# A change to a kernel

A Trainium2 kernel in raw Bass. Each change is traced through the code before it is run; then its result is given, and at the end why.

## The inputs

From the reference program:

~~~python
kernel_name = 'mk_perceiver_d2_seqx_r8_e2ea0e'
~~~

The reference program's inputs, by name, type and shape:

~~~text
x: float32 [8, 32, 128]
ctx_1024: float32 [8, 512, 128]
mask_BxS2_bk0: bool [8, 512]
L0_xattn_Wq: float32 [128, 128]
L0_xattn_bq: float32 [128]
L0_xattn_Wkv: float32 [256, 128]
L0_xattn_bkv: float32 [256]
L0_xattn_qn_w: float32 [8]
L0_xattn_qn_b: float32 [8]
L0_xattn_kn_w: float32 [8]
L0_xattn_kn_b: float32 [8]
L0_xattn_Wo: float32 [128, 128]
L0_xattn_bo: float32 [128]
L0_attn_qkv_w: float32 [3072, 128]
L0_attn_qn_w: float32 [64]
L0_attn_qn_b: float32 [64]
L0_attn_kn_w: float32 [64]
L0_attn_kn_b: float32 [64]
L0_attn_sinks: float32 [16]
L0_attn_proj_w: float32 [128, 1024]
L0_attn_proj_b: float32 [128]
L0_ffn_Wg: float32 [128, 8]
L0_ffn_W1: float32 [8, 128, 512]
L0_ffn_b1: float32 [8, 512]
L0_ffn_W2: float32 [8, 512, 128]
L0_ffn_b2: float32 [8, 128]
L0_ffn_Ws1: float32 [128, 512]
L0_ffn_bs1: float32 [512]
L0_ffn_Ws2: float32 [512, 128]
L0_ffn_bs2: float32 [128]
L1_xattn_W_ih: float32 [512, 256]
L1_xattn_W_hh: float32 [512, 128]
L1_xattn_b_ih: float32 [512]
L1_xattn_b_hh: float32 [512]
L1_xattn_Wq: float32 [128, 128]
L1_xattn_Wout: float32 [128, 256]
L1_xattn_b_out: float32 [128]
L1_attn_in_proj_w: float32 [4, 128, 512]
L1_attn_conv_w: float32 [4, 256, 4]
L1_attn_conv_b: float32 [4, 256]
L1_attn_x_proj_w: float32 [4, 256, 40]
L1_attn_dt_proj_w: float32 [4, 8, 256]
L1_attn_dt_proj_b: float32 [4, 256]
L1_attn_A_log: float32 [4, 256, 16]
L1_attn_D: float32 [4, 256]
L1_attn_out_proj_w: float32 [4, 256, 128]
L1_attn_ln_w: float32 [4, 128]
L1_attn_ln_b: float32 [4, 128]
L1_ffn_gate_W: float32 [8, 128]
L1_ffn_gate_b: float32 [8]
L1_ffn_wi_W: float32 [512, 128]
L1_ffn_wi_b: float32 [512]
L1_ffn_wo_W: float32 [128, 512]
L1_ffn_wo_b: float32 [128]
L1_ffn_lora_A: float32 [8, 4, 128]
L1_ffn_lora_B: float32 [8, 512, 4]
~~~

## The kernel

This version passes the check below. Parts that the changes do not touch are left out, as marked.

~~~python
import math
from contextlib import ExitStack
import concourse.bass as bass
import numpy as np
from concourse import mybir
ALU = mybir.AluOpType
ACT = mybir.ActivationFunctionType
AX = mybir.AxisListType.X
F32 = mybir.dt.float32
BF16 = mybir.dt.bfloat16
F16 = mybir.dt.float16
U32 = mybir.dt.uint32
U8 = mybir.dt.uint8
REDUCE = bass.bass_isa.ReduceOp
P = 128
B, S, D = 8, 32, 128
SK = 512
TOK = B * S
NJ = TOK // P
BT = B // NJ
# ... lines 21 to 26 left out
E, F = 8, 512
FC = F // P
ML, MI, MN, MR, MK = 4, 256, 16, 8, 4
MC = MI // P
# ... lines 31 to 38 left out
C_ID, C_CB8, C_BLK8, C_CB64, C_BLK64, C_ROT, C_COS, C_SIN, C_CAUSAL, C_HM, C_HM16, C_IOTA, C_NEG = np.cumsum(
    [0, P, P, P, P, P, P, S, S, S, 4, 16, 8]).tolist()
C_END = C_NEG + B * KC
V_NAMES = [("bq", 1), ("bk", 1), ("bv", 1), ("qw", 1), ("qb", 1), ("kw", 1), ("kb", 1), ("aqw", 1), ("aqb", 1),
           ("akw", 1), ("akb", 1), ("sink", AH), ("b1", E * FC), ("bs1", FC), ("bih", 4), ("bhh", 4),
           ("bout", 1), ("convw", ML * MC * MK), ("convb", ML * MC), ("dtb", ML * MC), ("mD", ML * MC),
           ("alog", ML * MC * MN), ("wib", FC)]
# ... lines 46 to 50 left out
def shape_constants():
    p = np.arange(P)
    c = np.zeros((P, C_END), np.float32)
    c[:, C_ID:C_ID + P] = np.eye(P)
# ... lines 55 to 76 left out
def pat(t, dims, off=0):
    return bass.AP(tensor=t.tensor, offset=t.offset + off, ap=[list(t.ap[0])] + [list(d) for d in dims])
class Steps:
    def __init__(self, eng, sem):
        self.eng, self.sem, self.n, self.base = eng, sem, 0, 0
    def __call__(self, ins):
        self.mark(ins)
        self.sync()
    def mark(self, ins):
        ins.then_inc(self.sem, 1)
        self.n += 1
    def sync(self):
        self.eng.wait_ge(self.sem, self.base + self.n)
def build(nc, arr, out, upto=99):
    with ExitStack() as ctx:
        def sb(name, shape, dt=F32):
            return ctx.enter_context(nc.sbuf_tensor(name, shape, dt))
        sem = {}
# ... lines 95 to 97 left out
        cst = sb("cst", [P, C_END])
# ... lines 99 to 101 left out
        ident = cst[:, C_ID:C_ID + P]
# ... lines 103 to 182 left out
        NG = 4
        NT = MN // NG * MC
        m_in = w1[:, 0:ML * 2 * MI]
        m_x = wqkv[:, 1600:1600 + ML * MC * 2 * MN]
# ... lines 187 to 191 left out
        biasT = sb("m_biasT", [2 * ML * MC, P])
# ... lines 193 to 195 left out
        upad = sb("upad", [P, 2, MC, BT, S + MK - 1])
        m_xT = [oT[:, i * P:(i + 1) * P] for i in range(2)]
        aneg = sb("aneg", [P, ML * MC * MN])
        bct = sb("bct", [P, 2, 2 * MN])
        m_ys = xnT
        consts = sb("m_consts", [P, 4])
        two, shifts, one = consts[:, 0:1], (consts[:, 1:2], consts[:, 2:3]), consts[:, 3:4]
# ... lines 203 to 211 left out
        m_eu, m_lu, m_sg, m_sz, m_abs, m_ln, m_inv, m_zp, m_zz, m_a1, m_a2 = [slot(11 + i // 2, i % 2) for i in range(10)] + [slot(11, 0)]
# ... lines 213 to 216 left out
        psum = ctx.enter_context(nc.psum_tensor("bank", [P, 8 * BANK], F32))
        bank = [psum[:, i * BANK:(i + 1) * BANK] for i in range(8)]
# ... lines 219 to 233 left out
        sems("d_late", "d_ssm", "m_turns", "m_comp", "m_wdt", "m_setup",
             "m_xt", "m_xp", "m_uz", "m_up", "m_uc", "m_sig", "m_uu", "m_p", "m_bcs", "m_inv",
             "m_zp", "m_sq", "m_a1", "m_delta", "m_dt", "m_duT", "m_dg", "m_da", "m_dA", "m_dbu", "m_scan",
# ... lines 237 to 240 left out
        SETUP = ML * MC * (MK + 1) + 3 + 6
# ... lines 242 to 245 left out
        def lstm_loop(engine, half, steps=None):
# ... lines 247 to 271 left out
        def over_pair(t):
            return pat(t, [[0, 2], [1, TOK]])
        @block.sync
        def _(sp):
            sp.dma_start(x_in[:, :, :], arr["x"].rearrange("(j p) d -> p j d", p=P)).then_inc(sem["d_x"], 16)
            sp.dma_start(cst[:, :], arr["cst"]).then_inc(sem["d_par"], 16)
# ... lines 278 to 289 left out
            m_proj = arr["mw"][:, ML * 2 * MI:ML * 2 * MI + ML * MC * (6 * MN + MR)].rearrange("p (n k) -> p n k", n=ML * MC)
            sp.dma_start(m_dt.rearrange("p (n k) -> p n k", n=ML * MC), m_proj[:, :, 6 * MN:]).then_inc(sem["d_ssm"], 16)
# ... lines 292 to 294 left out
            sp.dma_start(m_x.rearrange("p (n k) -> p n k", n=ML * MC), m_proj[:, :, 0:2 * MN]).then_inc(sem["d_late"], 16)
            sp.wait_ge(sem["f_y"], E + 1)
            sp.dma_start(m_in, arr["mw"][:, 0:ML * 2 * MI]).then_inc(sem["d_late"], 16)
            sp.wait_ge(sem["l_gxps"], 4)
            sp.dma_start(m_out, arr["mw"][:, ML * 2 * MI + ML * MC * (6 * MN + MR):]).then_inc(sem["d_late"], 16)
# ... lines 300 to 303 left out
        def _(pool):
# ... lines 305 to 320 left out
            pool.tensor_tensor(xbias[:, :, :], x_in[:, :, :], pat(r("bo"), [[0, NJ], [1, D]]), ALU.add) \
# ... lines 322 to 324 left out
            pool.tensor_tensor(wqk, wqk, pat(wmean[:, :], [[1, 2 * AH], [0, AD]]), ALU.subtract) \
# ... lines 326 to 334 left out
            pool.tensor_tensor(xbias[:, :, :], xres[:, :, :], pat(r("projb"), [[0, NJ], [1, D]]), ALU.add) \
# ... lines 336 to 345 left out
            pool.tensor_tensor(facc[:, :, :], xres[:, :, :], pat(T[:, 15, :], [[0, NJ], [1, D]]), ALU.add) \
# ... lines 347 to 349 left out
            pool.tensor_scalar(neg[:, :], cst[:, C_NEG:C_NEG + BH * KC], 1.0, 0.0, ALU.mult, ALU.add) \
                .then_inc(sem["l_zero"], 1)
            for n in range(ML * MC):
                pool.tensor_scalar(diagd[:, n * P:(n + 1) * P], ident, v("mD", n), 0.0, ALU.mult, ALU.add) \
                    .then_inc(sem["m_setup"], 1)
                for k in range(MK):
                    at = (n * MK + k) * P
                    pool.tensor_scalar(diagc[:, at:at + P], ident, v("convw", n * MK + k), 0.0, ALU.mult, ALU.add) \
                        .then_inc(sem["m_setup"], 1)
            pool.memset(upad[:, :, :, :, :], 0.0).then_inc(sem["m_setup"], 1)
            pool.wait_ge(sem["x_res"], 4)
            for t in decay:
                pool.memset(t.rearrange("p (n s) -> p n s", s=S)[:, :, 0], 0.0).then_inc(sem["m_setup"], 1)
            pool.tensor_scalar(aneg[:, :], aneg[:, :], -1.0, 0.0, ALU.mult, ALU.add).then_inc(sem["m_setup"], 1)
            def tile(c, i):
                return decay[c % 2][:, i * 512:(i + 1) * 512].rearrange("p (n b s) -> p n b s", b=BT, s=S)[:, :, :, 1:]
            pool.wait_ge(sem["m_setup"], SETUP)
            for c in range(2 * ML):
                l, s = divmod(c, 2)
                pool.wait_ge(sem["m_bcs"], c + 1)
                for ng in range(MN // NG):
# ... lines 371 to 377 stand in the diff
                                       pat(aneg[:, :], [[1, NG], [0, BT], [0, S - 1]], (l * MC + ch) * MN + ng * NG),
                                       ALU.mult).then_inc(sem["m_da"], 1)
        @block.scalar
        def _(act):
            step = Steps(act, sem["act_step"])
            act.dma_start(vec[:, :], arr["vec"]).then_inc(sem["d_par"], 16)
            act.dma_start(mask8[:, :], bass.AP(tensor=arr["mask"].tensor, offset=0, ap=[[0, P], [1, B * SK]])) \
               .then_inc(sem["d_mask"], 16)
            act.dma_start(rows[:, :], arr["rows"]).then_inc(sem["d_rows"], 16)
            act.dma_start(wqkv[:, :], arr["qkvT"]).then_inc(sem["d_attn"], 16)
            act.dma_start(projT[:, :], arr["projT"]).then_inc(sem["d_attn"], 16)
            def ln_rstd(n):
                act.wait_ge(sem["ln_var"], n + 1)
                step(act.activation(lnv[:, :], mv[:, :, 1], ACT.Ln, bias=eps5[:, :]))
                act.activation(rs[:, :], lnv[:, :], ACT.Exp, scale=-0.5).then_inc(sem["ln_rstd"], 1)
            act.preload_act_table_set("natural_log_exp_and_others")
            act.wait_ge(sem["eps_ready"], 2)
            act.wait_ge(sem["d_par"], 48)
            act.activation(aneg[:, :], v("alog", 0, ML * MC * MN), ACT.Exp).then_inc(sem["m_setup"], 1)
            ln_rstd(0)
            def k_square(s):
# ... lines 399 to 404 left out
                bias = xw[:, 2 * D:2 * D + 1] if s == 0 else xw[:, 2 * D + 1:2 * D + 2]
                act.activation(T[:, CENTRED[s % 3], 0:w], bank[p][:, 0:w], ACT.Identity, bias=bias)
                act.activation(T[:, 2 + p, 0:w], bank[p][:, 0:w], ACT.Square, bias=bias).then_inc(sem["k_sq"], 1)
            def k_rstd(s):
                w, p = (TOK if s == 0 else SK), s % 2
                act.wait_ge(sem["k_var"], s + 1)
                step(act.activation(T[:, 4 + p, 0:w], bank[2 + p][:, 0:w], ACT.Ln, bias=eps6[:, :]))
                if s >= 2:
                    act.wait_ge(sem["k_hat"], s - 1)
                act.activation(T[:, 6 + p, 0:w], T[:, 4 + p, 0:w], ACT.Exp, scale=-0.5).then_inc(sem["k_rstd"], 1)
# ... lines 415 to 419 left out
            def x_exp(i):
# ... lines 421 to 423 left out
                act.activation(T[:, 2 + i % 2, :], T[:, i % 2, :], ACT.Exp, bias=xneg[:, i:i + 1],
                               accum_out=xz[:, i:i + 1]).then_inc(sem["x_exp"], 1)
            def x_copy_pt(i):
# ... lines 427 to 429 left out
                act.activation(T[:, 6 + i % 2, :], bank[2 + i % 2][:, :], ACT.Copy).then_inc(sem["x_pt"], 1)
# ... lines 431 to 441 left out
            def a_rstd(m):
                act.wait_ge(sem["a_var"], m + 1)
                step(act.activation(T[:, 2 + m % 2, :], bank[2 + m % 2][:, :], ACT.Ln, bias=eps5[:, :]))
                if m >= 2:
                    act.wait_ge(sem["a_z0"], m - 1)
                act.activation(T[:, 4 + m % 2, :], T[:, 2 + m % 2, :], ACT.Exp, scale=-0.5).then_inc(sem["a_rstd"], 1)
            def a_vev(n):
                act.wait_ge(sem["a_vproj"], n + 1)
                act.activation(avals[:, n // 2, (n % 2) * 512:(n % 2) * 512 + 512], bank[4 + n][:, :], ACT.Copy) \
# ... lines 451 to 456 left out
            for j in range(NJ):
                act.wait_ge(sem["a_sub"], j + 1)
                act.activation(T[:, 4 + j, :], T[:, 2 + j, :], ACT.Exp)
                act.activation(asink[:, j, :], asink[:, j, :], ACT.Exp).then_inc(sem["a_exp"], 1)
                for n in ((0,), (1, 2, 3))[j]:
                    a_vev(n)
            for j in range(NJ):
                act.wait_ge(sem["a_pv"], j + 1)
                for half in range(2 - j):
                    act.activation(T[:, 8 + 2 * j + half, :], bank[2 + 2 * j + half][:, :], ACT.Copy) \
                       .then_inc(sem["a_oT"], 1)
            def l_high(i):
                act.wait_ge(sem["l_kv"], i + 1)
                at = i // 2 * SK
                act.activation((vs if i % 2 else ks)[0][:, at:at + SK], bank[6 + i % 2][:, :], ACT.Identity,
                               scale=lscale[:, i % 2:i % 2 + 1]).then_inc(sem["l_hi"], 1)
            ln_rstd(2)
            act.wait_ge(sem["m_turns"], 1)
            for k in range(2):
                act.activation(xpd[:, k * 512:(k + 1) * 512], bank[2 + k][0:MR, :], ACT.Copy).then_inc(sem["m_wdt"], 1)
            act.activation(biasT[:, :], bank[4][0:2 * ML * MC, 0:P], ACT.Copy).then_inc(sem["m_wdt"], 1)
            for l in range(ML):
                act.wait_ge(sem["m_comp"], l + 1)
                act.activation(wdt[l], bank[2 + l][:, :], ACT.Copy).then_inc(sem["m_wdt"], 1)
            act.wait_ge(sem["f_sub"], 1)
            act.activation(lg[:, :, :], lg[:, :, :], ACT.Exp).then_inc(sem["f_exp"], 1)
            act.preload_act_table_set("silu_and_others")
            for e in range(E + 1):
                for q in range(2):
# ... lines 486 to 488 left out
                    for fc in (2 * q, 2 * q + 1):
                        half = slice((fc % 2) * TOK, (fc % 2) * TOK + TOK)
                        bias = v("b1", e * FC + fc) if e < E else v("bs1", fc)
                        ins = act.activation(T[:, 2 * (e % 2) + q, half], bank[2 * (e % 2) + q][:, half], ACT.Silu,
                                             bias=bias)
                    ins.then_inc(sem["f_act"], 1)
                if e == 1:
                    act.wait_ge(sem["l_w"], 4)
                    act.wait_ge(sem["l_scale"], 1)
                    act.activation(lsp[:, 0, :], lw[:, 4 * D:13 * D], ACT.Identity, scale=lscale[:, 2:3]) \
# ... lines 499 to 505 left out
            def to_time(first):
                at = first.ap[1][0]
                return pat(first, [[1, B], [at, S]])
            for g in range(4):
                act.wait_ge(sem["l_gxps"], g + 1)
                share = bank[g][:, 0:TOK].rearrange("p (b t) -> p b t", b=B)
                for to in (gx32[:, 0:1, g * B:(g + 1) * B], gx[:, 0:1, 0, g, :]):
                    ins = act.activation(to_time(to), share, ACT.Identity, bias=gbias[:, g:g + 1],
                                         scale=lgx[:, g // 3:g // 3 + 1])
                ins.then_inc(sem["l_gx"], 1)
            act.preload_act_table_set("exp_and_others")
            def half(main=None, out=None, gates=None):
# ... lines 518 to 524 left out
                if gates:
                    g, t = gates
                    act.wait_ge(sem["g_ps"], nth(g, t))
                    act.activation(gact[:, g, :], bank[GATES[g]][:, 0:4 * BH], ACT.Tanh, scale=lgate[:, :]) \
                       .then_inc(sem["g_act"], 1)
                if main:
                    g, t = main
                    act.wait_ge(sem["s_sum"], nth(g, t))
                    act.activation(esp[:, g, 0, :], ssum[:, g, :], ACT.Exp, scale=lexp[:, :]) \
                       .then_inc(sem["e_hi"], 1)
                    act.activation(e32[:, g, :], ssum[:, g, :], ACT.Exp, scale=lexp[:, :]) \
                       .then_inc(sem["e_32"], 1)
                if gates:
                    g, t = gates
                    act.wait_ge(sem["c_new"], nth(g, t))
                    act.activation(tanhc[:, g, :], c2[:, g, :], ACT.Tanh, scale=0.5).then_inc(sem["c_tanh"], 1)
            act.wait_ge(sem["l_zero"], L_ZEROED)
            lstm_loop(act, half)
            act.preload_act_table_set("natural_log_exp_and_others")
            ln_rstd(4)
            act.wait_ge(sem["m_setup"], SETUP)
            def rstd(c):
                s = c % 2
                act.wait_ge(sem["ln_var"], LN_LAST + 2 + c)
                step(act.activation(lnv[:, s:s + 1], mv[:, s, 1:2], ACT.Ln, bias=eps5[:, :]))
                act.activation(rs[:, s:s + 1], lnv[:, s:s + 1], ACT.Exp, scale=-0.5).then_inc(sem["ln_rstd"], 1)
            def decays(c, first, end):
                for i in range(first, end):
                    act.wait_ge(sem["m_da"], c * NT + i + 1)
                    seqs = decay[c % 2][:, i * 512:(i + 1) * 512].rearrange("p (n s) -> p n s", s=S)[:, :, 1:]
                    act.activation(seqs, seqs, ACT.Exp).then_inc(sem["m_dA"], 1)
# ... lines 556 to 583 stand in the diff
                act.activation(bank[6][:, 0:TOK], m_zz, ACT.Square, bias=shifts[1]).then_inc(sem["m_sq"], 1)
# ... lines 585 to 600 stand in the diff
            ln_rstd(LN_LAST + 1 + 2 * ML)
            act.wait_ge(sem["f_sub"], 2)
            act.activation(lg[:, :, :], lg[:, :, :], ACT.Exp).then_inc(sem["f_exp"], 1)
            for fc in range(FC):
                half = slice((fc % 2) * TOK, (fc % 2) * TOK + TOK)
                act.wait_ge(sem["r_h"], fc + 1)
                act.activation(T[:, fc // 2, half], bank[fc][:, 0:TOK], ACT.Relu, bias=v("wib", fc)) \
                   .then_inc(sem["r_act"], 1)
        @block.vector
        def _(dve):
            step = Steps(dve, sem["dve_step"])
            dve.memset(eps5[:, :], 1e-5).then_inc(sem["eps_ready"], 1)
            dve.memset(eps6[:, :], 1e-6).then_inc(sem["eps_ready"], 1)
            def layernorm(n, src, affine=None):
                for j in range(NJ):
                    step.mark(dve.bn_stats(bn[:, j, :], src[:, j, :]))
                step.sync()
                for j in range(NJ):
                    ins = dve.bn_aggr(mv[:, j, :], bn[:, j, :])
                    if j < NJ - 1:
                        step.mark(ins)
                ins.then_inc(sem["ln_var"], 1)
                if affine is not None:
                    dve.wait_ge(sem["ln_var"], n + 1)
                    step.sync()
                    for j in range(NJ):
                        step.mark(dve.scalar_tensor_tensor(out=xn[:, j, :], in0=src[:, j, :], scalar=mv[:, j, 0:1],
# ... lines 628 to 654 left out
            def v_evac(b):
                dve.wait_ge(sem["v_proj"], b + 1)
                dve.tensor_copy(pat(vx[:, b * KC, :], [[1, SK]]), bank[4 + b % 2][:, :]).then_inc(sem["v_evac"], 1)
            def q_blocks(first):
# ... lines 659 to 661 left out
                for h in (first, first + 1):
                    ins = dve.tensor_scalar(qblk[:, h // 4, :, h % 4, :], T[:, 10, 0:TOK].rearrange("p (b s) -> p b s", b=B),
                                            cst[:, C_HM16 + h:C_HM16 + h + 1], None, ALU.mult)
# ... lines 665 to 692 left out
            def x_heads(b):
# ... lines 694 to 696 left out
                step(dve.tensor_tensor(T[:, 8, 0:P].rearrange("p (h q) -> p h q", h=4),
                                       o[:, 0:P].rearrange("p (h q) -> p h q", h=4),
                                       pat(cst[:, C_HM:C_HM + 4], [[1, 4], [0, S]]), ALU.mult))
                dve.tensor_reduce(oT[:, b * S:(b + 1) * S], pat(T[:, 8, :], [[1, S], [S, 4]]), AX, ALU.add) \
                   .then_inc(sem["x_oT"], 1)
            def l_size(to, of):
                step.mark(dve.tensor_reduce(to, of, AX, ALU.max, apply_absolute_value=True))
# ... lines 704 to 727 left out
            cos = pat(cst[:, C_COS:C_COS + S], [[0, 2 * B], [1, S]])
            sin = pat(cst[:, C_SIN:C_SIN + S], [[0, 2 * B], [1, S]])
# ... lines 730 to 738 left out
            def a_rope(m):
# ... lines 740 to 743 left out
                step.mark(dve.tensor_tensor(by_time(T[:, 10 + p, :]), by_time(T[:, 8 + p, :]), cos, ALU.mult))
# ... lines 745 to 759 left out
            def over_keys(t):
                return pat(t, [[1, AH], [0, S]])
            for j in range(NJ):
                dve.wait_ge(sem["a_score"], j + 1)
                for odd in range(2):
                    step.mark(dve.scalar_tensor_tensor(
                        out=pat(T[:, j, :], [[2 * S, AH // 2], [1, S]], odd * S),
                        in0=bank[j + 2 * odd][:, 0:AH // 2 * S].rearrange("p (h k) -> p h k", k=S), scalar=AD ** -0.5,
                        in1=pat(cst[:, C_CAUSAL:C_CAUSAL + S], [[0, AH // 2], [1, S]]), op0=ALU.mult, op1=ALU.add))
# ... lines 769 to 771 left out
                step.mark(dve.tensor_tensor(asink[:, j, :], v("sink", 0, AH), am[:, j, :], ALU.subtract))
# ... lines 773 to 775 left out
            for j in range(NJ):
# ... lines 777 to 782 left out
                for b in range(BT):
# ... lines 784 to 794 left out
            def over_experts(t):
                return pat(t, [[1, NJ], [0, E]])
            def gate_softmax():
# ... lines 798 to 804 left out
                for j in range(NJ):
                    step.mark(dve.max(m8[:, j, :], lg[:, j, :]))
                step.sync()
                for j in range(NJ):
                    step.mark(dve.max_index(i8[:, j, :], m8[:, j, :], lg[:, j, :]))
# ... lines 810 to 818 left out
            def l_scales():
                dve.wait_ge(sem["l_max"], 1)
                step.mark(dve.tensor_scalar(lpow[:, 0:1], lall[:, 1:2], lall[:, 0:1], float(P), ALU.mult, ALU.mult))
                step.mark(dve.tensor_scalar(lpow[:, 1:2], lall[:, 2:3], lall[:, 0:1], float(P), ALU.mult, ALU.mult))
                step(dve.tensor_copy(lpow[:, 2:3], lall[:, 3:4]))
                step(dve.tensor_scalar(lpow[:, :], lpow[:, :], 1e-20, None, ALU.max))
                step(dve.tensor_tensor(lpow[:, :].bitcast(U32), lpow[:, :].bitcast(U32),
                                       pat(expo[:, :].bitcast(U32), [[0, 3]]), ALU.bitwise_and))
                step(dve.tensor_scalar(linv[:, :], lpow[:, :], 2.0 ** -14, None, ALU.mult))
                step(dve.reciprocal(lscale[:, :], linv[:, :]))
                step.mark(dve.tensor_copy(ones[:, :], pat(lscale[:, 1:2], [[0, P]])))
                step.mark(dve.tensor_scalar(lexp[:, :], linv[:, 0:1], 0.5 / UNIT, None, ALU.mult))
                step(dve.memset(m1[:, :], 0.0))
                step.mark(dve.tensor_scalar(m1[LIFTED:LIFTED + 1, :], pat(lscale[LIFTED:LIFTED + 1, 0:1], [[0, 2]]),
                                            2.0 * UNIT * math.log(E_LIFT), None, ALU.mult))
                step.mark(dve.tensor_scalar(lgate[:, :], linv[:, 2:3], 0.5 / UNIT, None, ALU.mult))
                step.mark(dve.tensor_scalar(loh[:, :], linv[:, 2:3], 1.0 / UNIT, None, ALU.mult))
                for k in range(2):
                    step.mark(dve.tensor_scalar(lgx[:, k:k + 1], lscale[:, 2:3], UNIT * (k + 1), None, ALU.mult))
                step.mark(dve.tensor_tensor(gbias[:, :], v("bih", 0, 4), v("bhh", 0, 4), ALU.add))
                step.sync()
                step.mark(dve.tensor_scalar(gbias[:, 0:3], gbias[:, 0:3], lgx[:, 0:1], None, ALU.mult))
# ... lines 841 to 843 left out
            iota = cst[:, C_IOTA:C_IOTA + E]
# ... lines 845 to 850 left out
            step(dve.tensor_tensor(gw[:, :, :], m8[:, :, 0:2], pat(gm[:, :], [[1, NJ], [0, 2]]), ALU.mult))
            for j in range(NJ):
                for k in range(2):
                    step.mark(dve.tensor_scalar(cw[:, k, j, :], iota, i8f[:, j, k:k + 1], gw[:, j, k:k + 1],
# ... lines 855 to 886 left out
            def parts(t, n, k):
                return pat(t, [[1, n], [n, k]])
            for g in range(4):
# ... lines 890 to 892 left out
                step.mark(dve.tensor_tensor(mid, whole, high, ALU.subtract))
                step(dve.tensor_tensor(rest, whole, high, ALU.subtract))
                dve.tensor_tensor(low, rest, mid, ALU.subtract).then_inc(sem["l_gxlow"], 1)
            def half(main=None, out=None, gates=None):
                if out:
# ... lines 898 to 900 left out
                    step.mark(dve.tensor_tensor(opre[:, g, :], opre[:, g, :], rz[:, g, :], ALU.mult))
# ... lines 902 to 915 left out
                if main:
# ... lines 917 to 920 left out
                    dve.tensor_reduce(ssum[:, g, :], pat(bank[1][:, 0:1], [[1, BH * KC], [BANK, 2], [BH * KC, 2]]),
                                      mybir.AxisListType.XY, ALU.add).then_inc(sem["s_sum"], 1)
                if gates:
# ... lines 924 to 926 left out
                    step.mark(dve.scalar_tensor_tensor(out=fc2[:, g, :], in0=f, scalar=1.0, in1=c2[:, g, :],
                                                       op0=ALU.add, op1=ALU.mult))
                    step.mark(dve.scalar_tensor_tensor(out=ig[:, g, :], in0=i, scalar=1.0, in1=gg,
# ... lines 930 to 933 left out
                    step.mark(dve.tensor_scalar(o1[:, g, :], o, 1.0, UNIT, ALU.add, ALU.mult))
# ... lines 935 to 946 left out
                if main:
                    g, t = main
                    dve.wait_ge(sem["oh_ps"], nth(g, t))
                    step.mark(dve.tensor_scalar(oh[:, g, :], bank[5][:, 0:BH], loh[:, :], v("bout"), ALU.mult, ALU.add))
                    dve.wait_ge(sem["z_ps"], nth(g, t))
                    step(dve.tensor_reduce(zs[:, g, :], pat(bank[4][:, 0:1], [[KC, BH], [BH * KC, 2], [1, KC]]),
                                           mybir.AxisListType.XY, ALU.add))
                    step(dve.reciprocal(rz[:, g, :], zs[:, g, :]))
            for t, x in ((two, 2.0), (shifts[0], SHIFTS[0]), (shifts[1], SHIFTS[1]), (one, 1.0)):
# ... lines 956 to 962 left out
            def scan(q, i):
                n = q * NT + i
                dve.wait_ge(sem["m_dbu"], n + 1)
                dve.wait_ge(sem["m_dA"], n + 1)
                at = slice(i * 512, (i + 1) * 512)
                dve.tensor_tensor_scan(out=hid[q % 2][:, at], data0=decay[q % 2][:, at], data1=bank[i % 4][:, :],
                                       initial=0.0, op0=ALU.mult, op1=ALU.add).then_inc(sem["m_scan"], 1)
            def read_out(q, first, end):
                for n in range(first, end):
                    hT = bank[n // 2 % 4][:, n % 2 * TOK:(n % 2 + 1) * TOK]
                    c_n = bct[:, q % 2, MN + n:MN + n + 1]
                    dve.wait_ge(sem["m_ht"], q * MN // 2 + n // 2 + 1)
                    if n < 2:
                        ins = dve.tensor_scalar(cacc[n], hT, c_n, None, ALU.mult)
                    else:
                        dve.wait_ge(sem["m_cc"], q * MN + n - 1)
                        ins = dve.scalar_tensor_tensor(out=cacc[n % 2], in0=hT, scalar=c_n, in1=cacc[n % 2],
                                                       op0=ALU.mult, op1=ALU.add)
                    ins.then_inc(sem["m_cc"], 1)
            def gate(c):
                dve.wait_ge(sem["m_y"], c + 1)
                dve.tensor_tensor(m_ys[:, :], bank[4][:, 0:TOK], m_gate_z[c % 2], ALU.mult).then_inc(sem["m_g"], 1)
            def residual(c):
                l, s = divmod(c, 2)
                res, off = bank[6][:, 0:D], bank[6][:, D:2 * D]
                dve.wait_ge(sem["m_o"], c + 1)
                step(dve.tensor_tensor(res, xn[:, s, :], bank[5][:, 0:D], ALU.add))
                step(dve.bn_stats(bn[:, s, :], res))
                dve.bn_aggr(mv[:, s, :], bn[:, s, :]).then_inc(sem["ln_var"], 1)
                dve.wait_ge(sem["ln_var"], LN_LAST + 2 + c)
                step.mark(dve.scalar_tensor_tensor(out=off, in0=res, scalar=mv[:, s, 0:1], in1=r("lnw", l * D, D),
                                                   op0=ALU.subtract, op1=ALU.mult))
            def normalised(c):
                l, s = divmod(c, 2)
                dve.wait_ge(sem["ln_rstd"], LN_LAST + 2 + c)
                step.sync()
# ... lines 999 to 1008 stand in the diff
                dve.scalar_tensor_tensor(out=m_zp, in0=bank[7][:, TOK:2 * TOK], scalar=LEAD, in1=m_inv,
                                         op0=ALU.mult, op1=ALU.mult).then_inc(sem["m_zp"], 1)
            def first_factor(c):
                dve.wait_ge(sem["m_sq"], 2 * c + 1)
                dve.wait_ge(sem["m_zp"], c + 1)
                dve.scalar_tensor_tensor(out=m_a1, in0=bank[5][:, 0:TOK], scalar=PLUS[0], in1=m_zp,
                                         op0=ALU.add, op1=ALU.mult).then_inc(sem["m_a1"], 1)
            def steps_of_time(c):
                dve.wait_ge(sem["m_sq"], 2 * c + 2)
                dve.wait_ge(sem["m_a1"], c + 1)
                step(dve.scalar_tensor_tensor(out=m_a2, in0=bank[6][:, 0:TOK], scalar=PLUS[1], in1=m_a1,
                                              op0=ALU.add, op1=ALU.mult))
                dve.scalar_tensor_tensor(out=delta, in0=bank[4][:, 0:TOK], scalar=0.0, in1=m_a2,
                                         op0=ALU.max, op1=ALU.add).then_inc(sem["m_delta"], 1)
                dve.wait_ge(sem["m_delta"], 2 * c + 1)
                dve.tensor_tensor(du, delta, m_gate_u[c % 2], ALU.mult).then_inc(sem["m_delta"], 1)
            gated_u(0)
            gated_z(0)
            ratio(0)
            first_factor(0)
            steps_of_time(0)
            for q in range(2 * ML):
                c = q + 1 if q + 1 < 2 * ML else None
                scan(q, 0)
                if q:
                    gate(q - 1)
                scan(q, 1)
                if q:
                    residual(q - 1)
# ... lines 1038 to 1056 stand in the diff
            dve.wait_ge(sem["ln_xn"], LN_LAST + 1 + 2 * ML)
            step(dve.tensor_tensor(xres[:, :, :], xres[:, :, :], xn[:, :, :], ALU.add))
            layernorm(LN_LAST + 1 + 2 * ML, xres)
            step(dve.tensor_tensor(facc[:, :, :], xres[:, :, :], pat(r("wob"), [[0, NJ], [1, D]]), ALU.add))
            dve.wait_ge(sem["r_gate"], 1)
            step(dve.tensor_tensor(lg[:, :, :], bank[6][:, 0:NJ * E].rearrange("p (j e) -> p j e", j=NJ),
                                   pat(r("gateb", 0, E), [[0, NJ], [1, E]]), ALU.add))
            gate_softmax()
            for j in range(NJ):
                step.mark(dve.tensor_scalar(oneh[:, j, :], iota, i8f[:, j, 0:1], None, ALU.is_equal))
            step.sync()
            dve.wait_ge(sem["r_a"], 1)
            dve.tensor_tensor(loraa[:, :, :].rearrange("p j (e k) -> p (j e) k", k=LR),
                              bank[7][:, 0:NJ * E * LR].rearrange("p (n k) -> p n k", k=LR),
                              pat(oneh[:, :, :], [[1, NJ * E], [0, LR]]), ALU.mult).then_inc(sem["r_am"], 1)
            dve.wait_ge(sem["r_amps"], 1)
            dve.tensor_copy(cwT[:, :], bank[5][0:E * LR, 0:TOK]).then_inc(sem["r_amT"], 1)
            dve.wait_ge(sem["r_o"], 1)
            dve.tensor_tensor(xres[:, :, :], facc[:, :, :], bank[4][:, 0:TOK].rearrange("p (j d) -> p j d", j=NJ),
                              ALU.add).then_inc(sem["x_res"], 2)
        @block.tensor
        def _(pe):
# ... lines 1079 to 1085 left out
            cb8 = cst[:, C_CB8:C_CB8 + P]
# ... lines 1087 to 1110 left out
            def k_var(s):
# ... lines 1112 to 1115 left out
                pe.matmul(bank[2 + p][:, 0:w], cst[:, C_BLK8:C_BLK8 + P], T[:, 2 + p, 0:w], start=True, stop=True) \
# ... lines 1117 to 1172 left out
            def a_var(m):
# ... lines 1174 to 1176 left out
                pe.matmul(bank[2 + m % 2][:, :], cst[:, C_BLK64:C_BLK64 + P], T[:, m % 2, :], start=True, stop=True) \
                  .then_inc(sem["a_var"], 1)
            def a_rot(m):
# ... lines 1180 to 1182 left out
                pe.matmul(bank[4 + m % 2][:, :], cst[:, C_ROT:C_ROT + P], T[:, 8 + m % 2, :], start=True, stop=True) \
# ... lines 1184 to 1196 left out
            for j in range(NJ):
                for h in range(AH):
                    rowsh = slice(AD * (h % 2), AD * (h % 2) + AD)
                    for b in range(BT):
                        at = (h // 2) * TOK + (j * BT + b) * S
# ... lines 1202 to 1229 left out
            for l in range(ML):
                for ch in range(MC):
                    ins = pe.matmul(bank[2 + l][:, ch * MI:(ch + 1) * MI], xpd[:, l * MI + ch * P:l * MI + (ch + 1) * P],
# ... lines 1233 to 1302 left out
            def mm(out, lhsT, rhs, start=False, stop=False):
                return pe.matmul(out, lhsT, rhs, start=start, stop=stop, skip_group_check=True)
# ... lines 1305 to 1307 left out
            def x_gates(g, t):
                for k in range(3):
                    mm(bank[GATES[g]][:, 0:4 * BH], identb, gx[:, bass.ds(t, 1), k, :, g * BH:(g + 1) * BH], start=(k == 0))
            def h_gates(g):
                for k, n in MEETS:
                    for m in range(4):
                        mm(bank[GATES[g]][:, m * BH:(m + 1) * BH], weight(k, 4 + m), hsp[:, g, n, :])
            def output_gates(gates):
                g, t = gates
                for (k, n), ready in zip(MEETS, ("at_hi", "at_hi", "at_lo")):
                    if not (isinstance(t, int) and t == 0):
                        pe.wait_ge(sem[ready], nth(g, t - 1))
                    for m in range(4):
                        ins = mm(bank[GATES[g]][:, m * BH:(m + 1) * BH], weight(k, m), asp[:, g, n, :], stop=(n == 1))
                ins.then_inc(sem["g_ps"], 1)
            def half(main=None, out=None, gates=None):
# ... lines 1324 to 1328 left out
                def scores(k):
                    for i in range(BH * KC):
                        at = (g * BH * KC + i) * P
                        ins = mm(pat(bank[1 + k][:, 0:1], [[BH * KC, 2]], i), ks[k][:, at:at + P],
                                 pat(hsp[:, g, 0, 0:1], [[BH, 2]], i // KC), start=(i == 0), stop=(k == 0))
# ... lines 1334 to 1339 left out
                mm(bank[3][0:BH, 0:P], mc[:, g, :], identb, start=True, stop=True).then_inc(sem["m_t"], 1)
# ... lines 1341 to 1343 left out
                mm(bank[2][:, 0:BH * KC], pat(m1[:, g:g + 1], [[0, P]]), neg[:, :], stop=True) \
# ... lines 1345 to 1347 left out
                for k, n in MEETS:
                    ins = mm(bank[5][:, 0:BH], weight(k, 8), hsp[:, g, n, :], start=(k == 1), stop=(n == 1))
                ins.then_inc(sem["oh_ps"], 1)
                def values(k, n):
                    for i in range(BH * KC):
                        at = (g * BH * KC + i) * P
                        ins = mm(pat(bank[6][:, 0:1], [[BH, n]], i // KC), vs[k][:, at:at + P],
                                 pat(esp[:, g, 0, 0:1], [[BH * KC, n]], i), start=(k == 1 and i == 0), stop=(k == 0))
# ... lines 1356 to 1359 left out
                mm(bank[4][:, 0:2 * BH * KC], ones[:, :], esp[:, g, :, :].rearrange("p k i -> p (k i)"),
                   start=True, stop=True).then_inc(sem["z_ps"], 1)
                values(0, 2).then_inc(sem["v_ps"], 1)
            pe.wait_ge(sem["l_gxlow"], 4)
            pe.wait_ge(sem["l_rest"], 2 * B + 1)
            pe.wait_ge(sem["l_zero"], L_ZEROED)
            for g in range(2):
                x_gates(g, 0)
                h_gates(g)
            lstm_loop(pe, half)
            pe.wait_ge(sem["y_st"], 2 * S)
            for j in range(NJ):
                ins = pe.transpose(bank[7][:, j * P:(j + 1) * P],
                                   yT[:, j * BT:(j + 1) * BT, :].rearrange("p b t -> p (b t)"), ident)
            ins.then_inc(sem["y_tr"], 1)
            def mm(out, lhsT, rhs, start=False, stop=False):
                return pe.matmul(out, lhsT, rhs, start=start, stop=stop, skip_group_check=True)
            def turned(c):
                if c < 2:
                    pe.wait_ge(sem["ln_xn"], 5)
# ... lines 1380 to 1400 stand in the diff
                        at = ((l * MC + ch) * MK + k) * P
                        ins = mm(bank[5][:, ch * P:(ch + 1) * P].rearrange("p (b t) -> p b t", b=BT), diagc[:, at:at + P],
                                 upad[:, s, ch, :, k:k + S], stop=(k == MK - 1))
# ... lines 1404 to 1411 stand in the diff
                        ins = mm(bank[4][:, to * P:(to + 1) * P], wdt[l][:, ch * MI + to * P:ch * MI + (to + 1) * P],
                                 m_gate_u[s][:, ch * P:(ch + 1) * P], stop=(ch == MC - 1))
                ins.then_inc(sem["m_p"], 1)
                for ch in range(MC):
                    at = (l * MC + ch) * 2 * MN
                    ins = mm(bank[7][:, 0:2 * MN], m_gate_u[s][:, ch * P:(ch + 1) * P], m_x[:, at:at + 2 * MN],
                             start=(ch == 0), stop=(ch == MC - 1))
                ins.then_inc(sem["m_p"], 1)
            def turn_du(c):
                pe.wait_ge(sem["m_delta"], 2 * c + 2)
                for ch in range(MC):
                    ins = pe.transpose(bank[7][:, ch * P:(ch + 1) * P], du[:, ch * P:(ch + 1) * P], ident)
                ins.then_inc(sem["m_dt"], 1)
            def scan_input(q, first, end):
                s = q % 2
                for i in range(first, end):
                    ng, ch = divmod(i, MC)
                    if i == 0:
                        pe.wait_ge(sem["m_duT"], q + 1)
                        pe.wait_ge(sem["m_dg"], 4 * (q + 1))
                    if i >= 4:
                        pe.wait_ge(sem["m_scan"], q * NT + i - 3)
                    elif q:
                        pe.wait_ge(sem["m_cc"], (q - 1) * MN + 2 * i + 10)
                    pe.matmul(bank[i % 4][:, :], duT[s][:, ch * P:(ch + 1) * P], diagb[s][:, ng * 512:(ng + 1) * 512],
                              start=True, stop=True).then_inc(sem["m_dbu"], 1)
            def turn_state(q, first, end):
                for k in range(first, end):
                    if k < 4:
                        pe.wait_ge(sem["m_scan"], q * NT + 5 + k)
                    if k >= 4:
                        pe.wait_ge(sem["m_cc"], q * MN + 2 * (k - 4) + 2)
                    for n in (2 * k, 2 * k + 1):
                        for ch in range(MC):
                            at = (n // NG * MC + ch) * 512 + n % NG * P
                            ins = pe.transpose(bank[k % 4][:, n % 2 * TOK + ch * P:n % 2 * TOK + (ch + 1) * P],
                                               hid[q % 2][:, at:at + P], ident)
                    ins.then_inc(sem["m_ht"], 1)
            def skip_y(q):
                l, s = divmod(q, 2)
                for ch in range(MC):
                    mm(bank[4][:, ch * P:(ch + 1) * P], diagd[:, (l * MC + ch) * P:(l * MC + ch + 1) * P],
                       m_gate_u[s][:, ch * P:(ch + 1) * P], start=(ch == 0))
            def sum_y(q):
                for k in range(2):
                    pe.wait_ge(sem["m_cc"], (q + 1) * MN - 1 + k)
                    for ch in range(MC):
                        ins = mm(bank[4][:, ch * P:(ch + 1) * P], cacc[k][:, ch * P:(ch + 1) * P], ident, stop=(k == 1))
                ins.then_inc(sem["m_y"], 1)
            def project_out(c):
                l, s = divmod(c, 2)
                pe.wait_ge(sem["m_g"], c + 1)
                for ch in range(MC):
                    at = (l * MC + ch) * D
                    ins = mm(bank[5][:, 0:D], m_ys[:, ch * P:(ch + 1) * P], m_out[:, at:at + D],
                             start=(ch == 0), stop=(ch == MC - 1))
                ins.then_inc(sem["m_o"], 1)
# ... lines 1469 to 1496 stand in the diff
                if c:
                    turn_du(c)
                skip_y(q)
            sum_y(2 * ML - 1)
            project_out(2 * ML - 1)
            ln_transpose(LN_LAST + 1 + 2 * ML)
            pe.wait_ge(sem["ln_xT"], transposed(LN_LAST + 1 + 2 * ML))
            pe.wait_ge(sem["d_late"], 80)
            lora, wi, wo = fw[:, E:E + E * LR], fw[:, E + E * LR:E + E * LR + F], fw[:, E + E * LR + F:]
            for j in range(NJ):
                ins = pe.matmul(bank[6][:, j * E:(j + 1) * E], xnT[:, j * P:(j + 1) * P], fw[:, 0:E], start=True, stop=True)
            ins.then_inc(sem["r_gate"], 1)
            for j in range(NJ):
                ins = pe.matmul(bank[7][:, j * E * LR:(j + 1) * E * LR], xnT[:, j * P:(j + 1) * P], lora,
                                start=True, stop=True)
            ins.then_inc(sem["r_a"], 1)
            for fc in range(FC):
                if fc == FC - 1:
# ... lines 1515 to 1532 left out
def lay_out(i):
# ... lines 1534 to 1542 left out
    parts = {
# ... lines 1544 to 1552 left out
        "convw": a[n + "conv_w"].reshape(ML * MC, P, MK).transpose(1, 0, 2).reshape(P, -1),
        "convb": a[n + "conv_b"].reshape(ML * MC, P).T, "dtb": a[n + "dt_proj_b"].reshape(ML * MC, P).T,
        "mD": a[n + "D"].reshape(ML * MC, P).T,
        "alog": a[n + "A_log"].reshape(ML * MC, P, MN).transpose(1, 0, 2).reshape(P, -1),
# ... lines 1557 to 1563 left out
    xp = a[n + "x_proj_w"].reshape(ML, MC, P, MR + 2 * MN)
    xp = np.concatenate([xp[..., MR:]] * 3 + [xp[..., :MR]], -1).transpose(2, 0, 1, 3).reshape(P, -1)
    outs = {
        "x": a["x"].reshape(TOK, D), "cst": shape_constants(), "vec": vec, "rows": rows, "wx": wx, "ctxT": ctxT,
# ... lines 1568 to 1596 left out
~~~

## The check

Each version is built for the chip and then run in the instruction-level simulator with its race detector on. The run must end, and the outputs must be finite and agree with the reference within bounds. A version can fail by a data race, a semaphore race, a deadlock, NaN or inf, wrong values, a read of memory that it has not written, or a refusal by the build. The simulator fills memory that was never written with NaN and refuses most reads of bytes that still belong to an earlier tile.

## Change 1, to the kernel above

~~~diff
--- before.py
+++ after.py
@@ -371,7 +371,7 @@
                     pool.tensor_tensor(diagb[s][:, ng * 512:(ng + 1) * 512].rearrange("p (n t) -> p n t", t=P),
                                        pat(ident, [[0, NG], [1, P]]), pat(bct[:, s, ng * NG:(ng + 1) * NG], [[1, NG], [0, P]]),
                                        ALU.mult).then_inc(sem["m_dg"], 1)
-                pool.wait_ge(sem["m_delta"], 2 * c + 2)
+                pool.wait_ge(sem["m_delta"], 2 * c + 1)
                 for i in range(NT):
                     ng, ch = divmod(i, MC)
                     pool.tensor_tensor(tile(c, i), pat(delta, [[0, NG], [S, BT], [1, S - 1]], ch * P + 1),
@@ -556,28 +556,27 @@
             def turned_x(c):
                 act.wait_ge(sem["m_xt"], c + 1)
                 act.activation(m_xT[c % 2], bank[5][:, 0:P], ACT.Copy).then_inc(sem["m_xp"], 1)
+            def padded_u(c):
+                act.wait_ge(sem["m_uz"], 2 * c + 1)
+                act.activation(upad[:, c % 2, :, :, MK - 1:], bank[4][:, 0:TOK].rearrange("p (c b t) -> p c b t", c=MC, b=BT),
+                               ACT.Copy).then_inc(sem["m_up"], 1)
             def prepare(c):
                 s = c % 2
-                act.wait_ge(sem["m_uz"], 2 * c + 1)
-                act.activation(upad[:, s, :, :, MK - 1:], bank[4][:, 0:TOK].rearrange("p (c b t) -> p c b t", c=MC, b=BT),
-                               ACT.Copy).then_inc(sem["m_up"], 1)
+                act.wait_ge(sem["m_uc"], c + 1)
+                step(act.activation(m_eu, bank[5][:, 0:TOK], ACT.Exp, scale=-1.0))
+                step(act.activation(m_lu, m_eu, ACT.Ln, bias=one))
+                act.activation(m_sg, m_lu, ACT.Exp, scale=-1.0).then_inc(sem["m_sig"], 1)
                 act.wait_ge(sem["m_uz"], 2 * c + 2)
                 step(act.activation(m_eu, bank[6][:, 0:TOK], ACT.Exp, scale=-1.0))
                 step(act.activation(m_lu, m_eu, ACT.Ln, bias=one))
                 act.activation(m_sz, m_lu, ACT.Exp, scale=-1.0).then_inc(sem["m_sig"], 1)
-                act.wait_ge(sem["m_uc"], c + 1)
-                step(act.activation(m_eu, bank[5][:, 0:TOK], ACT.Exp, scale=-1.0))
-                step(act.activation(m_lu, m_eu, ACT.Ln, bias=one))
-                act.activation(m_sg, m_lu, ACT.Exp, scale=-1.0).then_inc(sem["m_sig"], 1)
                 act.wait_ge(sem["m_p"], 2 * c + 1)
-                step.mark(act.activation(m_abs, bank[4][:, 0:TOK], ACT.Abs))
+                step(act.activation(m_abs, bank[4][:, 0:TOK], ACT.Abs))
                 act.wait_ge(sem["m_p"], 2 * c + 2)
-                act.activation(bct[:, s, :], bank[7][:, 0:2 * MN], ACT.Copy).then_inc(sem["m_bcs"], 1)
-                step.sync()
-                act.wait_ge(sem["m_bcs"], c + 1)
                 step(act.activation(bank[7][:, TOK:2 * TOK], m_abs, ACT.Exp, scale=-1.0))
                 step(act.activation(m_ln, bank[7][:, TOK:2 * TOK], ACT.Ln, bias=two))
                 act.activation(m_inv, m_ln, ACT.Exp, scale=-1.0).then_inc(sem["m_inv"], 1)
+                act.activation(bct[:, s, :], bank[7][:, 0:2 * MN], ACT.Copy).then_inc(sem["m_bcs"], 1)
                 act.wait_ge(sem["m_zp"], c + 1)
                 step(act.activation(m_zz, m_zp, ACT.Square, scale=1.0 / LEAD))
                 act.activation(bank[5][:, 0:TOK], m_zz, ACT.Square, bias=shifts[0]).then_inc(sem["m_sq"], 1)
@@ -585,16 +584,19 @@
                 act.wait_ge(sem["m_dt"], c + 1)
                 act.activation(duT[s], bank[7][:, 0:TOK], ACT.Copy).then_inc(sem["m_duT"], 1)
             turned_x(0)
+            padded_u(0)
             prepare(0)
             for q in range(2 * ML):
                 c = q + 1 if q + 1 < 2 * ML else None
                 decays(q, 0, 5)
                 if q >= 1:
                     rstd(q - 1)
-                decays(q, 5, 7)
                 if c:
                     turned_x(c)
-                decays(q, 7, NT)
+                decays(q, 5, 6)
+                if c:
+                    padded_u(c)
+                decays(q, 6, NT)
                 if c:
                     prepare(c)
             rstd(2 * ML - 1)
@@ -999,10 +1001,10 @@
                 dve.scalar_tensor_tensor(out=xn[:, s, :], in0=bank[6][:, D:2 * D], scalar=rs[:, s:s + 1],
                                          in1=r("lnb", l * D, D), op0=ALU.mult, op1=ALU.add).then_inc(sem["ln_xn"], 1)
             def gated_u(c):
-                dve.wait_ge(sem["m_sig"], 2 * c + 2)
+                dve.wait_ge(sem["m_sig"], 2 * c + 1)
                 dve.tensor_tensor(m_gate_u[c % 2], bank[5][:, 0:TOK], m_sg, ALU.mult).then_inc(sem["m_uu"], 1)
             def gated_z(c):
-                dve.wait_ge(sem["m_sig"], 2 * c + 1)
+                dve.wait_ge(sem["m_sig"], 2 * c + 2)
                 dve.tensor_tensor(m_gate_z[c % 2], bank[6][:, 0:TOK], m_sz, ALU.mult)
             def ratio(c):
                 dve.wait_ge(sem["m_inv"], c + 1)
@@ -1038,19 +1040,23 @@
                 scan(q, 2)
                 if q:
                     normalised(q - 1)
-                for i in range(3, NT):
+                for i in range(3, 7):
                     scan(q, i)
+                read_out(q, 0, 2)
                 if c:
                     gated_u(c)
+                read_out(q, 2, 3)
+                scan(q, 7)
+                if c:
                     gated_z(c)
-                read_out(q, 0, 7)
+                read_out(q, 3, 6)
                 if c:
                     ratio(c)
-                read_out(q, 7, 10)
+                read_out(q, 6, 8)
                 if c:
                     first_factor(c)
                     steps_of_time(c)
-                read_out(q, 10, MN)
+                read_out(q, 8, MN)
             gate(2 * ML - 1)
             residual(2 * ML - 1)
             normalised(2 * ML - 1)
@@ -1380,21 +1386,18 @@
                 else:
                     pe.wait_ge(sem["ln_xn"], LN_LAST + c)
                 pe.transpose(bank[5][:, 0:P], xn[:, c % 2, :], ident).then_inc(sem["m_xt"], 1)
-            def project_in(c):
+            def project_in(c, z):
                 l, s = divmod(c, 2)
                 pe.wait_ge(sem["m_xp"], c + 1)
-                for n in range(2 * MC):
-                    at = (l * 2 * MC + n) * P
-                    ins = mm(bank[4 if n < MC else 6][:, n % MC * P:(n % MC + 1) * P], m_in[:, at:at + P], m_xT[s],
-                             start=(n % MC == 0), stop=True)
-                    if n % MC == MC - 1:
-                        ins.then_inc(sem["m_uz"], 1)
-            def bias(to, n, start):
-                return mm(to, biasT[:, :], pat(cst[0:2 * ML * MC, C_ID + n:C_ID + n + 1], [[0, P]]), start=start)
+                for n in range(MC):
+                    at = (l * 2 * MC + z * MC + n) * P
+                    ins = mm(bank[6 if z else 4][:, n * P:(n + 1) * P], m_in[:, at:at + P], m_xT[s], start=(n == 0), stop=True)
+                ins.then_inc(sem["m_uz"], 1)
+            def biases(to, n):
+                return mm(to[:, 0:TOK], biasT[:, :], pat(cst[0:2 * ML * MC, C_ID + n:C_ID + n + 1], [[1, MC], [0, P]]), start=True)
             def convolve(c):
                 l, s = divmod(c, 2)
-                for ch in range(MC):
-                    bias(bank[5][:, ch * P:(ch + 1) * P], l * MC + ch, ch == 0)
+                biases(bank[5], l * MC)
                 pe.wait_ge(sem["m_up"], c + 1)
                 for ch in range(MC):
                     for k in range(MK):
@@ -1404,8 +1407,6 @@
                 ins.then_inc(sem["m_uc"], 1)
             def project_u(c):
                 l, s = divmod(c, 2)
-                for to in range(MC):
-                    bias(bank[4][:, to * P:(to + 1) * P], ML * MC + l * MC + to, to == 0)
                 pe.wait_ge(sem["m_uu"], c + 1)
                 for ch in range(MC):
                     for to in range(MC):
@@ -1469,28 +1470,33 @@
             pe.wait_ge(sem["d_late"], 80)
             pe.wait_ge(sem["m_setup"], SETUP)
             turned(0)
-            project_in(0)
+            project_in(0, 0)
             convolve(0)
+            biases(bank[4], ML * MC)
+            project_in(0, 1)
             project_u(0)
             turn_du(0)
             for q in range(2 * ML):
                 c = q + 1 if q + 1 < 2 * ML else None
+                scan_input(q, 0, 2)
                 if q:
-                    scan_input(q, 0, 1)
                     sum_y(q - 1)
-                    scan_input(q, 1, 4)
+                scan_input(q, 2, 3)
+                if q:
                     project_out(q - 1)
-                else:
-                    scan_input(q, 0, 4)
-                scan_input(q, 4, 6)
+                scan_input(q, 3, 6)
                 if c:
                     turned(c)
                 scan_input(q, 6, 7)
                 if c:
-                    project_in(c)
+                    project_in(c, 0)
                     convolve(c)
+                turn_state(q, 0, 1)
+                if c:
+                    biases(bank[4], ML * MC + c // 2 * MC)
+                    project_in(c, 1)
+                turn_state(q, 1, 2)
                 scan_input(q, 7, 8)
-                turn_state(q, 0, 2)
                 if c:
                     project_u(c)
                 turn_state(q, 2, 8)
~~~

### Trace

1. Hunks in order.
 - Pool: the wait before the decay products drops from `m_delta` 2c+2 to 2c+1 (`delta`, `decay`).
 - ACT `prepare`: `padded_u` is split out (bank 4, `upad`, `m_up`). The sigmoid of u (`m_sg`) now precedes that of z (`m_sz`). `m_abs` becomes a full step. The copy to `bct` moves behind `m_inv`, and the ACT wait on `m_bcs` goes.
 - ACT loop: `turned_x` and `padded_u` are placed among `decays`.
 - DVE: the `m_sig` thresholds of `gated_u` and `gated_z` swap, and the scans and read-outs interleave.
 - PE: `project_in(c, z)` is halved (banks 4 and 6, `m_uz`). One `biases` matmul covers both channels (banks 5 and 4). The loop order changes.

2. Pool wait. `m_delta` reaches 2c+1 at the write of `delta` and 2c+2 at `du`. The printed products read `delta` and `aneg`, not `du`, so 2c+1 covers the read. Is `delta` overwritten too early? `steps_of_time(c+1)` follows `scan(c,7)`, which waits `m_dA` 8c+8. ACT raises that only after `m_da` 8c+8, so all eight Pool reads are over. `decay[c%2]` was last read by scans of c-2, which precede `steps_of_time(c)` on the DVE. Closed.

3. `m_sig`. ACT raises it for `m_sg` first (2c+1) and `m_sz` second (2c+2). `gated_u` waits 2c+1 and `gated_z` waits 2c+2, which match. `m_eu` is rewritten for z after the stepped `m_lu` has read it. The second `m_lu` follows the stepped `m_eu`, which is queued behind the `m_sg` activation on a strict FIFO engine. `m_a2` shares slot (11,0) with `m_eu`; `prepare(c)` ends on `m_dt` c+1, which follows `m_delta` 2c+2, so the next `m_eu` is late enough.

4. `biases`. The stationary operand is `biasT`, [16,128]. The moving operand is 16 identity rows with pattern [1,2],[0,128], so 256 columns, and the output is 256 fp32, within one bank. Column n+ch picks row n+ch. For c=7, n = 8+3*2 = 14, giving rows 14 and 15, the last. `x_gates` already pairs a flat output with a multi-dimensional moving operand. One start clears the bank and writes both halves; later matmuls accumulate. The lengths and meaning agree.

5. Bank 4. `project_in(c,0)` overwrites it: `gate(q-1)` read it, and `project_out(q-1)` waited `m_g` q. `biases(bank[4], …)` overwrites u: `convolve(c)` earlier waits `m_up` c+1, raised by the read in `padded_u`. `skip_y(q)` overwrites the dt projection only after `turn_du(c)` waits `m_delta` 2c+2, after `steps_of_time` read it. The first trip has the same order. Closed.

6. Banks 5 and 6. `turned(c)` waits `ln_xn`, so `residual` and `normalised` have left both. `biases(bank[5])` follows the `m_xp` wait, so `turned_x` has read. `project_in(c,1)` writes bank 6 later than before, and ACT reads it at `m_uz` 2c+2, the second increment. The squares overwrite banks 5 and 6 after `m_zp`, which `ratio` raises behind both gates on the DVE FIFO. Closed.

7. Deadlock, middle trip q=3, c=4. PE inputs 0 and 1 wait `m_cc` 42 and 44; `sum_y(2)` waits 47 and 48; all come from the finished DVE trip. DVE `scan(3,0)` has its input, and `gate(2)` gets `m_y`. `project_out(2)` gets `m_g`, so `residual(2)` proceeds after `scan(3,1)`. `scan(3,2)` has input 2, issued before `project_out`. ACT has done decays 0 to 4, then `rstd(2)`; `normalised(2)` frees `turned(4)`. ACT `turned_x(4)` gives `m_xp`, and `project_in(4,0)` gives `m_uz` 9. `padded_u(4)` needs only that and decay 5. `scan_input(3,6,7)` waits `m_scan` 27, which scan 2 gives.

8. Rest of that trip. `turn_state` 0 waits `m_scan` 29 and 1 waits 30, from scans 4 and 5, both before the DVE's first read-out. Scan 6 needs decay 6, which waits for `padded_u` and for `m_da` 31. `read_out(3,0,2)` needs `m_ht` 25. `gated_u(4)` needs `m_sig` 9, reached since `m_uc` came from `convolve`. `read_out(3,2,3)` needs `m_ht` 26, issued before input 7. `scan(3,7)` needs `m_dbu` 32, and input 7 waits `m_scan` 28. `project_u` needs `m_uu`, already raised.

9. States 2 and 3 wait `m_scan` 31 and 32; scan 7 precedes `read_out(3,3,6)`. State 7 waits `m_cc` 56, given by `read_out(3,6,8)` before `first_factor`. `ratio` needs `m_inv`, whose `m_p` came from `project_u`, before states 2 to 7. `turn_du(4)` waits `m_delta` 10 last. No cycle. For q=0 the `if q` parts vanish; for q=7 those of c vanish.

10. Scan banks. Input 7 writes bank 3 after `m_scan` 8q+4, while state 1 fills bank 1; state 3 reuses bank 3 only after scan 7. `cacc` of trip q is written after `m_ht`, issued after `sum_y(q-1)` on PE.

11. `bct` and bank 7. The copy now follows `m_inv`. Its source, columns 0:32, is disjoint from the Exp at 256:512. Could `turn_du(c)` overwrite 0:256 first? It waits `m_delta` 2c+2, which needs `m_sq`, raised by ACT squares behind the copy. The later `m_bcs` still precedes the wait for `m_zp`, so Pool's `diagb` work is only delayed. The removed ACT wait on `m_bcs` guarded no overlapping bytes.

12. Another question on bank 7: `ratio` waits `m_inv` and reads columns 256:512 while ACT may still copy columns 0:32. Nothing orders the two reads. The Trainium skill's PSUM page says that two engines reading one bank and quadrant at once do collide on silicon, disjoint columns included. The bytes are disjoint and neither access is a write, so this is a conflict only if the race detector counts reads against reads in one bank. That is the open risk.

13. `bct[s]` reuse: the write for c follows `m_p`, which follows `gated_u(c)`, which follows all of `read_out(c-2)` on the DVE. Pool's `diagb` of c-2 preceded the PE inputs of that trip. `upad[s]`, `m_gate_u[s]` and `m_xT[s]` alternate with two-trip gaps behind PE order.

14. Forecast: counts, order and byte lifetimes hold. The riskiest new access is the `bct` copy of bank 7. Its overwrite is closed by `pe.wait_ge(sem["m_delta"], 2 * c + 2)`; its overlap with the read in `ratio` remains the one way to fail, as a bank conflict. Passing is the likelier result.

Verdict before the run: it passes the check (chance of passing: 66 in 100).

### Result

The version failed with a data race.

~~~text
PsumBankConflict: PSUM bank conflict (core 0): DVE READ(bank) and the earlier Activation READ(bank) both use PSUM bank 7, partitions 0-31, and nothing orders them: the earlier instruction is Activation instruction #617 and engine DVE is only synchronized with Activation instructions through #616.
Prior Instruction I-978 : ACT Activation out=[dt.float32@bct_set:[[64, 128], [1, 32]]] in=[dt.float32@bank_set+3584:[[4096, 128], [1, 32]], 0, 1, 0] func=ActivationFunctionType.Copy  update:S[m_bcs]++1
Current Instruction I-2605 : DVE TensorScalarPtr wait:S[m_inv]>=1 out=[dt.float32@T_set+7424:[[8192, 128], [1, 256]]] in=[dt.float32@bank_set+3840:[[4096, 128], [1, 256]], 0.28157778313522575, dt.float32@T_set+7168:[[8192, 128], [1, 256]]] op0=AluOpType.mult reverse0=False op1=AluOpType.mult reverse1=False apply_transpose=False is_tensor_scalar_addr=False is_scalar_tensor_tensor=True is_tensor_tensor_scan=False negate_second_output=False  update:S[m_zp]++1
~~~

## Trying a fix

Step 12 found it: Activation #617 is the `bct` copy raising `m_bcs`, while the wait `m_inv` >= 1 of I-2605 in `ratio` covers only #616. The repair must put the copy inside that wait's reach; issuing it just before the `m_inv` activation does so without another wait.

~~~diff
--- before.py
+++ after.py
@@ -576,6 +576,6 @@
                 step(act.activation(bank[7][:, TOK:2 * TOK], m_abs, ACT.Exp, scale=-1.0))
                 step(act.activation(m_ln, bank[7][:, TOK:2 * TOK], ACT.Ln, bias=two))
+                act.activation(bct[:, s, :], bank[7][:, 0:2 * MN], ACT.Copy).then_inc(sem["m_bcs"], 1)
                 act.activation(m_inv, m_ln, ACT.Exp, scale=-1.0).then_inc(sem["m_inv"], 1)
-                act.activation(bct[:, s, :], bank[7][:, 0:2 * MN], ACT.Copy).then_inc(sem["m_bcs"], 1)
                 act.wait_ge(sem["m_zp"], c + 1)
                 step(act.activation(m_zz, m_zp, ACT.Square, scale=1.0 / LEAD))
~~~

The copy becomes an earlier ACT instruction than the one that raises `m_inv`, so `ratio` reads bank 7 after it. `m_inv` itself touches only SBUF, and both semaphores keep their counts. The copy still follows `m_p` 2c+2 and waits for nothing new, so no cycle appears. Banks 4, 5 and 6 were recounted for the same slip: each DVE read follows the last ACT read there. A second fault hidden in the reordered trips is the remaining risk. Chance of passing: 87 in 100.

The patched version passed the check.

The run confirms that the copy before `m_inv` orders it ahead of `ratio`'s read; the patched version was not run on a chip. The patch cures the fault and gives up only the copy's place behind `m_inv`, so `m_inv` now follows the copy. "The repair must put the copy inside that wait's reach" is too strict: by the code, `ratio` could also wait for `m_bcs` at `c + 1`, which was not run.

## Why change 1 failed

The deciding rule stands in the message and on the PSUM page of the Trainium skill: two engines may not use one bank and quadrant at once, reads against reads and disjoint columns included. Before the change the `bct` copy stood ahead of the `m_inv` activation, so the wait in `ratio` covered it.

A chip would likely be harmed (not run): where the reads overlap, that page gives `PSUM_COLLISION` with status 1004 and mostly wrong data for the readers.

The trace in hindsight. Step 12 found the exact pair: "Nothing orders the two reads", with the page's rule that such reads collide. It then made the verdict depend on whether "the race detector counts reads against reads in one bank". The check's list of failure kinds does not exempt reads, and the cited page counts them, so the fault should have carried the forecast.

Step 14 then weighed it wrongly. It rightly closed the PE overwrite with `pe.wait_ge(sem["m_delta"], 2 * c + 2)`, which does nothing for the DVE read, and left the overlap with `ratio` open. Yet it still called passing the likelier result.

Step 11 compared the moved copy with the Exp by bytes: the removed wait "guarded no overlapping bytes". That is true: the copy reads columns 0:32 and the Exp writes columns 256:512. Both run on the scalar engine, so they are no pair of two engines, and the patched version does not restore that wait. Against the DVE read in `ratio`, though, bytes are the wrong measure: in PSUM, bank and quadrant count between two engines. The recounted semaphore values in steps 7 to 9 agree with the code.

To carry over. When a PSUM access is moved behind the increment that releases another engine, check whether that engine then touches the same bank and quadrant with nothing else to order the two, even if both only read and the columns are disjoint.
